# A change to a kernel

A Trainium2 kernel in raw Bass. Each change is traced through the code before it is run; then its result is given, and at the end why.

## The inputs

From the reference program:

~~~python
kernel_name = 'mk_gnn_resnorm_d4_gnn_r32_3bca52'
~~~

The reference program's inputs, by name, type and shape:

~~~text
x: float32 [3125, 128]
src: int32 [100000]
dst: int32 [100000]
edge_attr_16: float32 [100000, 16]
edge_attr_32: float32 [100000, 32]
edge_type_9: int32 [100000]
L0_gnn_Wl1: float32 [128, 128]
L0_gnn_bl1: float32 [128]
L0_gnn_Wr1: float32 [128, 128]
L0_gnn_Wl2: float32 [128, 128]
L0_gnn_bl2: float32 [128]
L0_gnn_Wr2: float32 [128, 128]
L1_gnn_W_msg: float32 [128, 128]
L1_gnn_b_msg: float32 [128]
L1_gnn_edge_embed: float32 [9, 128]
L1_gnn_W_ih: float32 [384, 128]
L1_gnn_W_hh: float32 [384, 128]
L1_gnn_b_ih: float32 [384]
L1_gnn_b_hh: float32 [384]
L2_gnn_vn_emb: float32 [1, 128]
L2_gnn_conv_edge_w: float32 [3, 16, 128]
L2_gnn_conv_edge_b: float32 [3, 128]
L2_gnn_conv_w1: float32 [3, 128, 256]
L2_gnn_conv_b1: float32 [3, 256]
L2_gnn_conv_w2: float32 [3, 256, 128]
L2_gnn_conv_b2: float32 [3, 128]
L2_gnn_bn_gamma: float32 [3, 128]
L2_gnn_bn_beta: float32 [3, 128]
L2_gnn_vn_w1: float32 [2, 128, 256]
L2_gnn_vn_b1: float32 [2, 256]
L2_gnn_vn_g1: float32 [2, 256]
L2_gnn_vn_be1: float32 [2, 256]
L2_gnn_vn_w2: float32 [2, 256, 128]
L2_gnn_vn_b2: float32 [2, 128]
L2_gnn_vn_g2: float32 [2, 128]
L2_gnn_vn_be2: float32 [2, 128]
L3_gnn_Wl0: float32 [128, 128]
L3_gnn_bl0: float32 [128]
L3_gnn_Wr0: float32 [128, 128]
L3_gnn_br0: float32 [128]
L3_gnn_We0: float32 [32, 128]
L3_gnn_att0: float32 [4, 32]
L3_gnn_b0: float32 [128]
L3_gnn_g0: float32 [128]
L3_gnn_be0: float32 [128]
L3_gnn_Wl1: float32 [128, 128]
L3_gnn_bl1: float32 [128]
L3_gnn_Wr1: float32 [128, 128]
L3_gnn_br1: float32 [128]
L3_gnn_We1: float32 [32, 128]
L3_gnn_att1: float32 [4, 32]
L3_gnn_b1: float32 [128]
L3_gnn_g1: float32 [128]
L3_gnn_be1: float32 [128]
L3_gnn_Wl2: float32 [128, 128]
L3_gnn_bl2: float32 [128]
L3_gnn_Wr2: float32 [128, 128]
L3_gnn_br2: float32 [128]
L3_gnn_We2: float32 [32, 128]
L3_gnn_att2: float32 [1, 128]
L3_gnn_b2: float32 [128]
L3_gnn_g2: float32 [128]
L3_gnn_be2: float32 [128]
~~~

## The kernel

This version passes the check below. Parts that the changes do not touch are left out, as marked.

~~~python
import concourse.bass as bass
from concourse import mybir
from contextlib import ExitStack
F32, I32 = mybir.dt.float32, mybir.dt.int32
ALU, ACT, AX = mybir.AluOpType, mybir.ActivationFunctionType, mybir.AxisListType
P = 128
D = 128
N, E = 3125, 100000
TILES = -(-N // P)
NP = TILES * P
CH = 4
GE = CH * P
# ... lines 13 to 19 left out
NSP = STEPS + 12
BF16, F16 = mybir.dt.bfloat16, mybir.dt.float16
TYPES = 9
# ... lines 23 to 26 left out
COLS = [(a, min(512, NP - a)) for a in range(0, NP, 512)]
DVE_SHARE, ACT_SHARE = 72, 96
AHEAD = 7
HALF = NP // 2
COUNTED = NP + TYPES + 1
BLOCKS = [range(4 * b, min(4 * b + 4, TILES)) for b in range(-(-TILES // 4))]
BANKS = len(BLOCKS)
# ... lines 34 to 39 left out
def stages():
    whole = lambda *names: [(*n, False) for n in names]
    pieces = lambda *names: [(*n, True) for n in names]
    def norm(name):
        return pieces(("dve", f"{name} norm stats"), ("act", f"{name} norm root"), ("dve", f"{name} norm out"))
    yield from whole(("pool", "constants"), ("dve", "step tables 1"), ("pe", "sum of tile ends"),
# ... lines 46 to 51 stand in the diff
        yield from pieces(("pe", f"sage {l} neighbours"), ("dve", f"sage {l} mean"), ("pe", f"sage {l} self"),
                          ("dve", f"sage {l} add"), ("act", f"sage {l} relu"))
        if l == 2:
            yield from norm("sage")
        yield from pieces(("pe", f"sage {l} transpose"), ("act", f"sage {l} transposed"))
    yield from whole(("dve", "gru edges"))
    yield from pieces(("pe", "gru messages"), ("act", "gru messages out"), ("pe", "gru r"), ("act", "gru r gate"),
# ... lines 59 to 61 left out
    yield from norm("gru")
    yield from pieces(("pe", "gru transpose"), ("act", "gru transposed"))
    for l in range(3):
        yield from pieces(("pe", f"gin {l} rows"), ("act", f"gin {l} rows out"))
        yield from whole(("dve", f"gin {l} edges"))
        if l < 2:
            yield from whole(("pe", f"gin {l} virtual up"), ("act", f"gin {l} virtual up out"),
                             ("pe", f"gin {l} virtual down"), ("act", f"gin {l} virtual down out"),
                             ("dve", f"gin {l} virtual node"))
        yield from pieces(("dve", f"gin {l} add"), ("pe", f"gin {l} up 0"), ("act", f"gin {l} up 0 out"),
                          ("pe", f"gin {l} up 1"), ("act", f"gin {l} up 1 out"), ("pe", f"gin {l} down"),
                          ("act", f"gin {l} down out"), ("dve", f"gin {l} residual"))
    yield from pieces(("pe", "gin transpose"))
    yield from norm("gin")
    for l in range(3):
        yield from pieces(("pe", f"gat {l} transpose"), ("act", f"gat {l} transposed"), ("pe", f"gat {l} left"),
# ... lines 78 to 81 left out
        yield from whole(("dve", f"gat {l} edges"))
        yield from norm(f"gat {l}")
    yield from pieces(("dve", "gat 2 affine"), ("act", "gat 2 relu"))
    yield from norm("last")
ORDER = list(stages())
ENGINE = {name: engine for engine, name, _ in ORDER}
TURNS = {name: sum(not s[2] for s in ORDER[:k]) for k, (_, name, _) in enumerate(ORDER)}
PIECES = {name: sum(s[2] for s in ORDER[:k]) for k, (_, name, _) in enumerate(ORDER)}
def build(nc, a, out):
    ctx = ExitStack()
    with ctx:
        def sb(name, shape, dt=F32):
            return ctx.enter_context(nc.sbuf_tensor(name, shape, dt))
        def sem(name):
            return ctx.enter_context(nc.semaphore(name))
        res = sb("res", [P, NP])
        ht = sb("ht", [P, NP])
        agg = sb("agg", [P, NSP * 16])
        hr = sb("hr", [P, NP])
        w1 = sb("w1", [P, NP])
        w2 = sb("w2", [P, NP])
# ... lines 103 to 105 left out
        cnt = xr[0:TYPES + 1, :]
        rdeg = sb("rdeg", [P, TILES])
# ... lines 108 to 113 left out
        ident = sb("ident", [P, P])
        iota_d = sb("iota_d", [P, P])
        iota_t = sb("iota_t", [P, TYPES])
# ... lines 117 to 119 left out
        selcnt = sb("selcnt", [TYPES + 1, 1])
        ends, endi, past_g = hr[:, 2000:2000 + GROUPS], hr[0:TILES - 1, 2200:2200 + GROUPS].bitcast(I32), \
            hr[:, 2400:2400 + GROUPS]
        past, gstep = hr[:, 2600:2600 + NSP], hr[:, 2900:2900 + NSP]
        gl = sb("gl", [P, 1])
        steps_to_end = sb("steps_to_end", [TILES - 1, 1], I32)
        type_counts = sb("type_counts", [P, TILES * (TYPES + 1)])
        node_ids = xr[:, NP:NP + HALF].bitcast(F16)
# ... lines 128 to 134 left out
        dloc = sb("dloc", [P, NSP * CH])
# ... lines 136 to 142 left out
        rows_i = hr[0:CROWS, 0:RW].bitcast(I32)
        rows_f = w2[0:CROWS, 0:RW]
        pen = w2[0:CROWS, RW:2 * RW]
        arena = sb("rows_and_onehots", [P, 2 * RING * CH * D])
        Gall = arena[:, 0:RING * CH * D]
        G = [Gall[:, i * CH * D:(i + 1) * CH * D] for i in range(RING)]
        OH = [arena[:, (RING + i) * CH * P:(RING + i + 1) * CH * P] for i in range(RING)]
        TOHB = [sb(f"TOHB{i}", [P, CH, TYPES + 1], BF16) for i in range(2)]
# ... lines 151 to 160 stand in the diff
        ea4 = [hr[:, i * P:(i + 1) * P] for i in range(RING)]
        WT = [hr[:, RING * P + i * CH * 132:RING * P + (i + 1) * CH * 132] for i in range(2)]
        spare = [w[:, k * 512:(k + 1) * 512] for w in (w1, w2) for k in range(6)]
        rows = spare[0:RING]
        OHT, msg, lk = spare[0:RING], spare[RING:RING + 2], spare[RING + 2:RING + 4]
        far = hr[:, 2080:2080 + CH * P]
        OHTB = ([hr[:, 2592 + i * 256:2592 + (i + 1) * 256].bitcast(BF16) for i in range(2)]
# ... lines 168 to 197 left out
        for k in VEC_ROWS:
            n = a[k].shape[1]
            W[k] = sb("r_" + k, [P, n])
            loads.append((W[k][:, :], a[k].to_broadcast([P, n])))
        ps = ctx.enter_context(nc.psum_tensor("ps", [P, 4096], F32))
        def bank(i, n=512, p=P):
            return ps[0:p, 512 * i:512 * i + n]
        table = nc.dram_tensor("node_table", (NP, D), F32, kind="Internal").ap()
        adjacency = nc.dram_tensor("adjacency", (TILES * P, NP), F32, kind="Internal").ap()
        adjacency_t = nc.dram_tensor("adjacency_turned", (TILES * P, NP), F32, kind="Internal").ap()
# ... lines 208 to 210 left out
        turn = sem("turn")
        piece = [sem(f"piece{p}") for p in range(len(COLS))]
        loaded = sem("loaded")
        lists_in = sem("lists_in")
        stored = sem("stored")
        dlink = sem("dlink")
        alink = sem("alink")
        plink = sem("plink")
        fcopy = sem("fcopy")
        n_loads, n_lists = len(loads) + 1, 6
        gathered = [sem(f"gathered{q}") for q in range(RING)]
        edge_rows_in = [sem(f"edge_rows{q}") for q in range(RING)]
# ... lines 223 to 230 stand in the diff
        onehots_stored = [sem(f"onehots_stored{i}") for i in range(2)]
# ... lines 232 to 238 stand in the diff
            d["gathered"], d["gathered before"] = gathered, list(before["gathered"])
            used = [-(-(GROUPS - q) // RING) for q in range(RING)]
            d["landed"], d["passes before"] = groups_landed, len(EDGES)
            before["gathered"] = [b + 16 * CH * k for b, k in zip(before["gathered"], used)]
            d["listed"], d["listed before"] = lists_made, before["listed"]
            before["listed"] += GROUPS // 2 + 1
# ... lines 245 to 259 left out
        def begin(eng, name):
            if TURNS[name]:
                eng.wait_ge(turn, TURNS[name])
            if PIECES[name]:
                for p in range(len(COLS)):
                    eng.wait_ge(piece[p], PIECES[name])
        def by_piece(eng, name):
            assert (name, True) in [s[1:] for s in ORDER]
            eng.wait_ge(turn, TURNS[name])
            for p, (c, w) in enumerate(COLS):
                if PIECES[name]:
                    eng.wait_ge(piece[p], PIECES[name])
                yield p, slice(c, c + w), range(c // P, (c + w) // P)
# ... lines 273 to 277 left out
        def held(eng, semaphore, value):
            if not (isinstance(value, int) and value < 1):
                eng.wait_ge(semaphore, value)
# ... lines 281 to 294 left out
        def columns_of(b):
            return slice(BLOCKS[b][0] * P, (BLOCKS[b][-1] + 1) * P)
        @block.sync
        def _(sp):
            sp.dma_start(src_g[:, 0:CHUNKS], a["src_cols"]).then_inc(lists_in, 16)
            sp.dma_start(endi[:, :], a["dst_ends"].to_broadcast([TILES - 1, GROUPS])).then_inc(lists_in, 16)
# ... lines 301 to 303 left out
            sp.dma_start(res[:, :].rearrange("p (t f) -> p t f", f=D),
# ... lines 305 to 313 left out
            def store_turned(s, u):
                row = s * P if isinstance(s, int) else sp.snap(s * P)
                held(sp, onehots_copied, s + 1)
                for to, staged in ((onehots32, turned32), (onehots16, turned16)):
                    sp.dma_start(to[bass.ds(row, P), :], staged[u % 2]).then_inc(onehots_stored[u % 2], 16)
            def edge_rows(S, l_at, depth, parts, then=None):
                sp.wait_ge(stored, IN_TABLE[l_at])
                def load(s, u):
                    g = sp.value_load(group_i[0:1, bass.ds(s, 1)], min_val=0, max_val=GROUPS - 1)
                    held(sp, S["projected"], s - depth + 1)
                    if "scanned" in S:
                        held(sp, S["scanned"], s - depth + 1)
# ... lines 326 to 330 left out
                with sp.Fori(1, NSG // RING) as j:
                    for u in range(RING):
                        load(j * RING + u, u)
            sp.wait_ge(turn, TURNS["step order"] + 1)
            pen_dst = pen_rows.rearrange("(p k h c) e -> h p k (c e)", k=2, h=4, c=CH)
            for h in range(4):
# ... lines 337 to 357 stand in the diff
                    i = k * TILES + t
                    held(sp, summed_up, TILES + i - len(ADJ) + 1 if i >= len(ADJ) else 0)
                    sp.dma_start(ADJ[i % len(ADJ)], adjacency_t[t * P:(t + 1) * P, :]).then_inc(counts_in[i % len(ADJ)], 16)
            for l in range(3):
                store(f"gin {l} rows out", hr, table)
                def gin_parts(g, u, s, l=l):
                    sp.dma_start(ea1[u % 4][0:64, :], a["ea16"][bass.ds(g * 64, 64), :]).then_inc(GIN[l]["edge_data"][u], 16)
# ... lines 365 to 374 left out
            for l in range(3):
                store(f"gat {l} left out", hr, table)
                H = HEADS[l]
                begin(sp, f"gat {l} edges")
# ... lines 379 to 381 left out
                def gat_parts(g, u, s, l=l, H=H):
                    sp.dma_start(ea4[u][:, :], a["ea32"][bass.ds(g * P, P), :]).then_inc(GAT[l]["edge_data"][u], 16)
                    sp.dma_start(pn[u][0:CH * H, :],
                                 pen_rows[bass.ds(g * 16, CH * H), :]).then_inc(GAT[l]["edge_data"][u], 16)
                    for of, to in ((onehots16, OHTB[u % 4]), (onehots32, OHT[u])):
                        sp.dma_start(to, of[bass.ds(s * P, P), :]).then_inc(GAT[l]["edge_data"][u], 16)
                edge_rows(GAT[l], f"gat {l} edges", 4, gat_parts)
            for p, (c, w) in enumerate(COLS):
                sp.wait_ge(piece[p], PIECES["last norm out"] + 1)
                if c + w <= N:
                    sp.dma_start(out[c:c + w].rearrange("(t p) f -> p t f", p=P),
                                 res[:, c:c + w].rearrange("p (t f) -> p t f", f=D)).then_inc(stored, 16)
                else:
                    assert w == P
                    sp.dma_start(out[c:N], res[0:N - c, c:c + w]).then_inc(stored, 16)
            sp.wait_ge(stored, IN_TABLE["gat 2 edges"] + 16 * len(COLS))
        @block.gpsimd
        def _(pool):
            n = 0
            def link(ins):
                nonlocal n
                n += 1
                ins.then_inc(plink, 1)
                pool.wait_ge(plink, n)
            for m in (ident, ones, selcnt):
# ... lines 407 to 416 left out
            link(pool.affine_select(out=ident[:, :], in_=ident[:, :], compare_op=ALU.not_equal, fill=1.0, base=0,
                                    pattern=[[-1, P]], channel_multiplier=1))
            link(pool.affine_select(out=selcnt[:, :], in_=selcnt[:, :], compare_op=ALU.not_equal, fill=1.0, base=-TYPES,
                                    pattern=[[0, 1]], channel_multiplier=1))
            exact = dict(allow_small_or_imprecise_dtypes=True)
            pool.iota(iota_d[:, :], [[1, P]], base=0, channel_multiplier=0, **exact)
            pool.iota(iota_t[:, :], [[1, TYPES]], base=0, channel_multiplier=0, **exact)
            pool.iota(iota_s[:, :], [[1, NSP]], base=0, channel_multiplier=0, **exact)
            pool.iota(node_ids, [[1, NP]], base=-HALF, channel_multiplier=0, **exact)
            pool.iota(pcol[:, 0:1], [[0, 1]], base=0, channel_multiplier=1, **exact)
            pool.iota(pcol[:, 1:2], [[0, 1]], base=P, channel_multiplier=P, **exact).then_inc(turn, 1)
            def order_fields(s):
                g = pool.value_load(group_i[0:1, bass.ds(s, 1)], min_val=0, max_val=GROUPS - 1)
                pool.tensor_copy(fields[:, bass.ds(s * 16, 16)], packed[:, bass.ds(g * 16, 16)]).then_inc(fcopy, 1)
            pool.wait_ge(turn, TURNS["step order"])
# ... lines 432 to 443 stand in the diff
                    pool.tensor_copy(idx8[slot][:, :], src_g[:, bass.ds(k * 2 * CH, 2 * CH)]).then_inc(S["listed"], 1)
                def fetch_rows(slot, part, S=S):
                    for i in range(part * CH, (part + 1) * CH):
                        q = (2 * slot + part) % RING
                        pool.indirect_dma_start(
                            out=G[q][:, (i % CH) * D:(i % CH + 1) * D], out_offset=None, in_=table[:, :],
                            in_offset=bass.IndirectOffsetOnAxis(ap=idx8[slot][:, i:i + 1], axis=0),
# ... lines 451 to 457 left out
                def fetch_groups(k, slot, S=S, list_rows=list_rows, fetch_rows=fetch_rows, announce=announce):
                    if not (isinstance(k, int) and k < RING // 2):
                        done = pool.value_load(taken_i[0:1, bass.ds(k * 2 + (1 - RING), 1)], min_val=1, max_val=STEPS)
# ... lines 461 to 479 left out
        def _(act):
            n = 0
            def stage(name):
                assert ENGINE[name] == "act"
                begin(act, name)
# ... lines 485 to 491 left out
            def out_of_psum(name, dst, func=ACT.Copy, **more):
                for p, cs, _ in pieces(name):
                    if func == ACT.Copy:
                        act.copy(dst[:, cs], ps[:, cs]).then_inc(piece[p], 1)
                    else:
                        act.activation(dst[:, cs], ps[:, cs], func, **more).then_inc(piece[p], 1)
            def order_fields(s):
                g = act.value_load(group_i[0:1, bass.ds(s, 1)], min_val=0, max_val=GROUPS - 1)
                act.copy(fields[:, bass.ds(s * 16, 16)], packed[:, bass.ds(g * 16, 16)]).then_inc(fcopy, 1)
            act.wait_ge(turn, TURNS["step order"])
            with act.Fori(0, ACT_SHARE // 8) as j:
                for k in range(8):
                    order_fields(j * 8 + (DVE_SHARE + k))
            begin(act, "adjacency")
            act.sem_inc(bank_copied, PARTS)
            for t in range(TILES):
# ... lines 508 to 514 stand in the diff
                    act.wait_ge(bank_counted, steps * PARTS + (b + 1))
                    act.copy(totals[t % 2][:, cs], counted).then_inc(bank_copied, 1)
            out_of_psum("x transposed", ht)
            begin(act, "type counts out")
            for c, w in COLS:
                m = act.copy(cnt[:, c:c + w], ps[0:TYPES + 1, c:c + w])
# ... lines 521 to 535 stand in the diff
                    root_of("sage norm root")
                out_of_psum(f"sage {l} transposed", ht)
            out_of_psum("gru messages out", w2)
            out_of_psum("gru r gate", w1, ACT.Sigmoid, bias=gbias[:, 0:1])
            for p, cs, _ in pieces("gru n"):
                act.activation(w1[:, cs], w1[:, cs], ACT.Tanh, bias=W["col_L1_gnn_b_ih"][:, 2:3]).then_inc(piece[p], 1)
            out_of_psum("gru z gate", w2, ACT.Sigmoid, bias=gbias[:, 1:2])
            root_of("gru norm root")
            out_of_psum("gru transposed", ht, ACT.Identity, bias=vn[:, 0:1])
            for l in range(3):
                out_of_psum(f"gin {l} rows out", hr)
                S = GIN[l]
                begin(act, f"gin {l} edges")
# ... lines 549 to 551 left out
                def copy_turned(s, u):
                    act.wait_ge(onehots_turned, s + 1)
                    held(act, onehots_stored[u % 2], (s - u % 2) * 16)
                    act.copy(turned32[u % 2], bank(4 + u % 2))
                    act.copy(turned16[u % 2], bank(4 + u % 2)).then_inc(onehots_copied, 1)
# ... lines 557 to 566 left out
                if l < 2:
                    stage(f"gin {l} virtual up out")
                    for k in range(2):
                        v = act.activation(vm[:, k:k + 1], ps[:, 512 * k:512 * k + 1], ACT.Relu,
                                           scale=vs1[:, 2 * l + k:2 * l + k + 1], bias=vb1[:, 2 * l + k:2 * l + k + 1])
                    v.then_inc(turn, 1)
                    stage(f"gin {l} virtual down out")
                    act.activation(vt[:, :], ps[:, 0:1], ACT.Relu, scale=vs2[:, l:l + 1],
                                   bias=vb2[:, l:l + 1]).then_inc(turn, 1)
                for k in range(2):
                    out_of_psum(f"gin {l} up {k} out", w2 if k == 0 else hr, ACT.Relu,
# ... lines 578 to 581 left out
            for l in range(3):
# ... lines 583 to 590 left out
                for k in range(3):
                    for p, cs, ts in pieces(f"gat {l} right part {k}"):
                        act.copy(right_parts[:, k, ts.start:ts.stop],
                                 w1[:, cs].rearrange("p (t f) -> p t f", f=D)).then_inc(piece[p], 1)
                begin(act, f"gat {l} edges")
                act.wait_ge(stored, IN_TABLE[f"gat {l} edges"])
                def body(s, u, S=S, H=H, C=C, KH=CH * H):
                    if on(s):
# ... lines 599 to 604 left out
                        act.activation(bank(0, KH), fall[:, 0:KH], ACT.Exp, scale=-1.0)
                        act.activation(wt[:, :, C], fall[:, 0:KH], ACT.Exp, scale=-1.0).then_inc(S["weight"], 1)
                    if on(s + 2):
                        act.wait_ge(S["seg_max"], s + 3)
                        act.copy(segout[u % 2][:, 0:CH * (H + 1)], bank(5, CH * (H + 1))).then_inc(S["seg_out"], 1)
                    held(act, S["onehot"], s + AHEAD)
                    for c in range(CH):
                        act.activation(far[:, c * P:(c + 1) * P], iota_d[:, :], ACT.Abs, scale=-1.0,
                                       bias=dloc[:, bass.ds((s + AHEAD) * CH + c, 1)]).then_inc(S["far"], 1)
                    act.wait_ge(S["far"], (s + AHEAD + 1) * CH)
                    held(act, S["scattered"], s)
# ... lines 616 to 623 left out
        def _(pe):
            def stage(name):
                assert ENGINE[name] == "pe"
                begin(pe, name)
# ... lines 628 to 630 left out
            def transpose_all(name, x):
                for p, _, ts in pieces(name):
                    for t in ts:
                        m = pe.transpose(ps[:, t * P:(t + 1) * P], x[:, t * P:(t + 1) * P], ident[:, :])
                    m.then_inc(piece[p], 1)
            def rows_of(name, xt, w):
                for p, _, ts in pieces(name):
                    for t in ts:
                        m = pe.matmul(ps[:, t * P:(t + 1) * P], xt[:, t * P:(t + 1) * P], w, start=True, stop=True)
                    m.then_inc(piece[p], 1)
            def features_of(name, *terms):
                for p, cs, _ in pieces(name):
                    for k, (w, x) in enumerate(terms):
                        m = pe.matmul(ps[:, cs], w, x[:, cs], start=(k == 0), stop=(k == len(terms) - 1))
                    m.then_inc(piece[p], 1)
            def scatter(s, u, S):
                if not (isinstance(s, int) and s < 2):
                    pe.wait_ge(S["added"], s - 1)
                for c in range(CH):
                    m = pe.matmul(bank(u % 2, P), rows[u][:, c * D:(c + 1) * D], OH[u][:, c * P:(c + 1) * P],
                                  start=(c == 0), stop=(c == CH - 1))
                return m
            stage("sum of tile ends")
            pe.matmul(bank(1, GROUPS, 1), ones[0:TILES - 1, 0:1], past_g[0:TILES - 1, :], start=True, stop=True)
            pe.matmul(bank(0, NSP), ones[0:TILES - 1, :], past[0:TILES - 1, :], start=True, stop=True).then_inc(turn, 1)
            begin(pe, "adjacency")
            def count_edges(s, u):
                t = pe.value_load(tile_i[0:1, bass.ds(s, 1)], min_val=0, max_val=TILES - 1)
                pe.wait_ge(edge_onehots, s + 1)
                for b in range(PARTS):
                    pe.wait_ge(bank_copied, t * PARTS + (b + 1))
                    for c in range(CH):
                        to = ps[:, columns_of(b)] if b < BANKS else bank(BANKS, TYPES + 1)
                        of = SOH[u % 2][c][:, columns_of(b)] if b < BANKS else TOHB[u % 2][:, c, :]
                        m = pe.matmul(to, TARGETS[u % 2][:, c * P:(c + 1) * P], of,
                                      start=(isinstance(s, int) and s == 0 and c == 0), stop=(c == CH - 1),
                                      skip_group_check=True)
                    m.then_inc(bank_counted, 1)
            pe.sem_inc(bank_counted, PARTS)
            walk(pe, count_edges, rounds=2)
# ... lines 671 to 689 stand in the diff
                    m = pe.matmul(to, x[:, j * P:(j + 1) * P], adj[:, j * P:(j + 1) * P],
                                  start=(j == 0), stop=(j == TILES - 1))
                m.then_inc(summed_up, 1)
            turn_tile(0)
            for t in range(TILES):
                if t + 1 < TILES:
# ... lines 696 to 702 stand in the diff
                    i = SUMS.index(name) * TILES + t
                    pe.wait_ge(counts_in[i % len(ADJ)], 16 * (i // len(ADJ) + 1) + FIRST_IN[i % len(ADJ)])
                    pe.wait_ge(sums_out, TILES + i - 3)
                    sum_tile(bank(i % 4, P), x, ADJ[i % len(ADJ)])
            for l in (1, 2):
                if l == 2:
                    sum_rows("sage 2 edges", hr)
                rows_of(f"sage {l} neighbours", agg, W[f"L0_gnn_Wl{l}"][:, :])
                rows_of(f"sage {l} self", ht, W[f"L0_gnn_Wr{l}"][:, :])
                transpose_all(f"sage {l} transpose", hr if l == 1 else res)
            sum_rows("gru edges", res)
            Wih, Whh = ([W[f"L1_gnn_W_{v}h"][:, k * D:(k + 1) * D] for k in range(3)] for v in "ih")
            features_of("gru messages", (W["L1_gnn_W_msg"][:, :], agg), (W["L1_aug"][:, :], cnt))
            features_of("gru r", (Wih[0], w2), (Whh[0], ht))
            features_of("gru hn", (Whh[2], ht))
            features_of("gru in", (Wih[2], w2))
            features_of("gru z", (Wih[1], w2), (Whh[1], ht))
            transpose_all("gru state rows", hr)
            transpose_all("gru transpose", res)
            for l in range(3):
                transpose_all(f"gin {l} rows", ht)
                S = GIN[l]
                begin(pe, f"gin {l} edges")
                def project(s, u, S=S, l=l):
# ... lines 727 to 729 left out
                    pe.matmul(bank(2 + u % 2), ea1[u % 4][:, :], W["L2_conv_edge"][:, l * CH * D:(l + 1) * CH * D],
                              start=True, stop=True).then_inc(S["projected"], 1)
                project(0, 0)
                def body(s, u, S=S, project=project, turns=l == 0):
# ... lines 734 to 737 left out
                    if turns:
                        held(pe, onehots_copied, s - 1)
                        for c in range(CH):
                            m = pe.transpose(bank(4 + u % 2)[:, c * P:(c + 1) * P], OH[u][:, c * P:(c + 1) * P], ident[:, :])
                        m.then_inc(onehots_turned, 1)
                walk(pe, body, rounds=13)
                if l < 2:
                    stage(f"gin {l} virtual up")
                    for k in range(2):
                        m = pe.matmul(ps[:, 512 * k:512 * k + 1], W["L2_gnn_vn_w1"][:, (2 * l + k) * D:(2 * l + k + 1) * D],
                                      vsum[:, :], start=True, stop=True)
                    m.then_inc(turn, 1)
                    stage(f"gin {l} virtual down")
                    for k in range(2):
                        m = pe.matmul(ps[:, 0:1], W["L2_gnn_vn_w2"][:, (2 * l + k) * D:(2 * l + k + 1) * D],
                                      vm[:, k:k + 1], start=(k == 0), stop=(k == 1))
                    m.then_inc(turn, 1)
# ... lines 755 to 758 left out
                features_of(f"gin {l} down", (down[0], w2), (down[1], hr))
            transpose_all("gin transpose", w1)
            for l in range(3):
# ... lines 762 to 765 left out
                transpose_all(f"gat {l} transpose", res if l == 0 else w1)
                rows_of(f"gat {l} left", ht, W[f"L3_gnn_Wl{l}"][:, :])
                rows_of(f"gat {l} right", ht, W[f"L3_gnn_Wr{l}"][:, :])
                begin(pe, f"gat {l} edges")
                term = [bank(1), bank(2)]
                score_t, scan_back, seg_max = bank(3, P, KH), bank(4, KH + CH), bank(5, CH * (H + 1))
                max_of_edge, sums = bank(6, KH), bank(7, H * (C + 1))
                def project(s, u, S=S, l=l):
                    t = pe.value_load(tile_i[0:1, bass.ds(s, 1)], min_val=0, max_val=TILES - 1)
                    right = [xrb[:, bass.ds(t * (3 * D) + k * D, D)] for k in range(3)]
                    pe.wait_ge(S["edge_data"][u], rows_landed(s, u, S))
                    held(pe, S["attended"], s - 1)
# ... lines 778 to 783 left out
                def sum_weighted(s, u, S=S, H=H, C=C):
                    pe.wait_ge(S["weighted"], s + 1)
                    held(pe, S["added"], s)
# ... lines 787 to 791 left out
                def body(s, u, S=S, H=H, C=C, KH=KH, project=project, sum_weighted=sum_weighted):
# ... lines 793 to 800 left out
                    if on(s + 2):
                        pe.wait_ge(S["scanned"], s + 3)
                        pe.matmul(scan_back, scanned[0:KH + CH, :], ident[0:KH + CH, 0:KH + CH], start=True,
# ... lines 804 to 815 left out
                    if on(s + 3):
                        pe.wait_ge(S["score"], s + 4)
                        pe.transpose(score_t, score[(u + 3) % 4][:, 0:KH], ident[:, :]).then_inc(S["score_t"], 1)
# ... lines 819 to 821 left out
        def _(dve):
            n = 0
            def link(ins):
                nonlocal n
                n += 1
                ins.then_inc(dlink, 1)
                dve.wait_ge(dlink, n)
            def stage(name):
                assert ENGINE[name] == "dve"
                begin(dve, name)
# ... lines 832 to 836 left out
            def per_row(name, n):
                return W[name][:, None, :].to_broadcast([P, n, D])
# ... lines 839 to 845 left out
            def norm_out(name, dst, x):
                for p, _, ts in pieces(name):
                    link(dve.reciprocal(rstd[:, ts.start:ts.stop], root[:, ts.start:ts.stop]))
                    for t in ts:
                        ins = dve.tensor_scalar(dst[:, t * D:(t + 1) * D], x[:, t * D:(t + 1) * D], st[:, t, 0:1],
                                                rstd[:, t:t + 1], ALU.subtract, ALU.mult)
                    ins.then_inc(piece[p], 1)
            targets = bank(7, P)
            def one_hot(s, u, S):
                dve.tensor_tensor(OH[u][:, :].rearrange("p (c d) -> p c d", d=P),
                                  dloc[:, bass.ds(s * CH, CH)][:, :, None].to_broadcast([P, CH, P]),
                                  targets[:, None, :].to_broadcast([P, CH, P]), ALU.is_equal).then_inc(S["onehot"], 1)
            def finish(S):
# ... lines 859 to 863 left out
                dve.sem_inc(turn, 1)
            stage("step tables 1")
            dve.wait_ge(lists_in, 16 * n_lists)
            link(dve.tensor_copy(ends[0:TILES - 1, :], endi[:, :]))
            link(dve.tensor_scalar(pcol[:, 2:3], pcol[:, 0:1], float(P - 1), None, ALU.is_equal))
# ... lines 869 to 874 left out
            dve.tensor_scalar(past[0:TILES - 1, :], iota_s[0:TILES - 1, :], gl[0:TILES - 1, 0:1], None,
                              ALU.is_gt).then_inc(turn, 1)
            stage("step tables 2")
            link(dve.tensor_copy(tstep[:, :], bank(0, NSP)))
            link(dve.tensor_tensor(gstep[:, :], iota_s[:, :], tstep[:, :], ALU.subtract))
# ... lines 880 to 886 left out
            link(dve.tensor_tensor(taken_g[:, :], bank(1, GROUPS, 1), iota_s[0:1, 0:GROUPS], ALU.add))
# ... lines 888 to 891 left out
            dve.tensor_scalar(pk[:, 0], chunks(src_g[:, 0:CHUNKS]), float(HALF), None, ALU.subtract)
# ... lines 893 to 897 left out
            dve.tensor_scalar(pk[:, 3], pk[:, 3], 0.0, float(TYPES - 1), ALU.max, ALU.min).then_inc(turn, 1)
            dve.wait_ge(turn, TURNS["step order"])
            def order_fields(s):
                g = dve.value_load(group_i[0:1, bass.ds(s, 1)], min_val=0, max_val=GROUPS - 1)
                dve.tensor_copy(fields[:, bass.ds(s * 16, 16)], packed[:, bass.ds(g * 16, 16)]).then_inc(fcopy, 1)
# ... lines 903 to 910 left out
            link(dve.tensor_tensor(stepped(dloc), fview[:, :, 1], tstep[:, :, None].to_broadcast([P, NSP, CH]),
                                   ALU.subtract))
# ... lines 913 to 915 left out
            link(dve.tensor_tensor(pv[:, :, 1:P], rv[:, :, 1:P], rv[:, :, 0:P - 1], ALU.is_equal))
            link(dve.tensor_scalar(pv[:, :, 1:P], pv[:, :, 1:P], 1.0, BIG, ALU.subtract, ALU.mult))
# ... lines 918 to 927 left out
                link(dve.tensor_scalar(scale[:, :], V[g][:, :], INV, None, ALU.mult))
                link(dve.tensor_tensor(bias[:, :], V[b][:, :], scale[:, :], ALU.mult))
                link(dve.tensor_tensor(bias[:, :], bias[:, :], V[be][:, :], ALU.add))
            link(dve.tensor_tensor(gbias[:, :], V_gru[0][:, 0:2], V_gru[1][:, 0:2], ALU.add))
            dve.tensor_copy(vn[:, :], V["vn_emb"][:, :]).then_inc(turn, 1)
            stage("adjacency")
# ... lines 934 to 942 stand in the diff
                for c in range(CH):
                    m = dve.tensor_scalar(SOH[u % 2][c], node_ids, fields[:, bass.ds(s * 16 + c, 1)], None, ALU.is_equal)
                m.then_inc(edge_onehots, 1)
# ... lines 946 to 955 stand in the diff
                dve.wait_ge(sums_out, first + TILES)
                dve.sem_inc(turn, 1)
            def add_sums(s, u, S):
                t = dve.value_load(tile_i[0:1, bass.ds(s, 1)], min_val=0, max_val=TILES - 1)
                if not (isinstance(s, int) and s < 1):
                    dve.wait_ge(S["added"], s)
# ... lines 962 to 970 stand in the diff
                for p, _, ts in pieces(f"sage {l} mean"):
                    for t in ts:
                        cs = slice(t * D, (t + 1) * D)
                        ins = dve.scalar_tensor_tensor(out=w1[:, cs], in0=ps[:, cs], scalar=rdeg[:, t:t + 1],
                                                       in1=W[f"L0_gnn_bl{l}"][:, :], op0=ALU.mult, op1=ALU.add)
                    ins.then_inc(piece[p], 1)
                for p, cs, _ in pieces(f"sage {l} add"):
                    dve.tensor_tensor(w1[:, cs], w1[:, cs], ps[:, cs], ALU.add).then_inc(piece[p], 1)
            for p, cs, ts in pieces("sage norm stats"):
                link(dve.tensor_tensor(w1[:, cs], hr[:, cs], res[:, cs], ALU.add))
                row_stats(p, ts, w1)
            norm_out("sage norm out", res, w1)
            sums_of("gru edges")
            for p, cs, _ in pieces("gru hn gated"):
                dve.scalar_tensor_tensor(out=w1[:, cs], in0=ps[:, cs], scalar=V_gru[1][:, 2:3], in1=w1[:, cs],
                                         op0=ALU.add, op1=ALU.mult).then_inc(piece[p], 1)
            for p, cs, _ in pieces("gru in add"):
                dve.tensor_tensor(w1[:, cs], w1[:, cs], ps[:, cs], ALU.add).then_inc(piece[p], 1)
            for p, cs, _ in pieces("gru state"):
                link(dve.tensor_tensor(hr[:, cs], ht[:, cs], w1[:, cs], ALU.subtract))
                link(dve.tensor_tensor(hr[:, cs], hr[:, cs], w2[:, cs], ALU.mult))
                dve.tensor_tensor(hr[:, cs], hr[:, cs], w1[:, cs], ALU.add).then_inc(piece[p], 1)
            for p, cs, ts in pieces("gru norm stats"):
                link(dve.tensor_tensor(w1[:, cs], ps[:, cs], res[:, cs], ALU.add))
                row_stats(p, ts, w1)
            norm_out("gru norm out", res, w1)
            for l in range(3):
                S = GIN[l]
                stage(f"gin {l} edges")
                link(dve.memset(agg[:, 0:NP], 0.0))
                link(dve.tensor_copy(targets, iota_d[:, :]))
# ... lines 1002 to 1004 left out
                def add_term(s, u, S=S):
                    need = dve.value_load(need_i[0:1, bass.ds(s, 1)], min_val=1, max_val=GROUPS)
                    at = dve.value_load(slot_i[0:1, bass.ds(s, 1)], min_val=0, max_val=(RING - 1) * CH * D)
                    dve.wait_ge(S["landed"], need + S["passes before"] * GROUPS)
                    dve.wait_ge(S["projected"], s + 1)
                    dve.tensor_tensor(rows[u], Gall[:, bass.ds(at, CH * D)], bank(2 + u % 2),
# ... lines 1011 to 1023 left out
                if l < 2:
                    stage(f"gin {l} virtual node")
                    dve.tensor_tensor(vn[:, :], vn[:, :], vt[:, :], ALU.add).then_inc(turn, 1)
# ... lines 1027 to 1034 left out
            for p, cs, ts in pieces("gin norm stats"):
                link(dve.tensor_tensor(w1[:, cs], ps[:, cs], res[:, cs], ALU.add))
                row_stats(p, ts, w1)
            norm_out("gin norm out", res, w1)
            slot_of = [dve.alloc_register(f"slot_of_step{u}") for u in range(RING)]
            tile_of = [dve.alloc_register(f"tile_of_step{u}") for u in range(RING)]
            for l in range(3):
# ... lines 1042 to 1046 left out
                for p, cs, ts in pieces(f"gat {l} left out"):
                    dve.tensor_tensor(tiled(hr[:, cs]), tiled(ps[:, cs]), per_row(f"L3_gnn_bl{l}", len(ts)),
                                      ALU.add).then_inc(piece[p], 1)
                for p, cs, ts in pieces(f"gat {l} right out"):
                    dve.tensor_tensor(tiled(w1[:, cs]), tiled(ps[:, cs]), per_row(f"L3_gnn_br{l}", len(ts)),
                                      ALU.add).then_inc(piece[p], 1)
                for k in (1, 2):
                    for p, cs, ts in pieces(f"gat {l} right rest {k}"):
                        dve.tensor_tensor(tiled(w1[:, cs]), tiled(w1[:, cs]),
                                          right_parts[:, k - 1, ts.start:ts.stop], ALU.subtract).then_inc(piece[p], 1)
                stage(f"gat {l} edges")
# ... lines 1058 to 1060 left out
                term = [bank(1), bank(2)]
                score_t, scan_back, seg_max = bank(3, P, KH), bank(4, KH + CH), bank(5, CH * (H + 1))
                max_of_edge, sums = bank(6, KH), bank(7, HC)
                att = W[f"L3_gnn_att{l}"]
                def load_tile(s, u):
                    dve.reg_load(tile_of[u], tile_i[0:1, bass.ds(s, 1)])
# ... lines 1067 to 1086 left out
                def max_drop(s, u):
                    dve.wait_ge(S["new_max"], s + 1)
                    dve.tensor_tensor(mdif[u % 2][:, 0:H], tile_max[0], mnew[:, 0:H],
                                      ALU.subtract).then_inc(S["max_drop"], 1)
# ... lines 1091 to 1114 left out
                def attend(s, u):
                    dve.wait_ge(S["leaky"], s + 1)
                    dve.tensor_tensor(lk[u % 2].rearrange("p (c f) -> p c f", f=D),
                                      term[u % 2].rearrange("p (c f) -> p c f", f=D), att[:, None, :].to_broadcast([P, CH, D]), ALU.mult).then_inc(S["attended"], 1)
# ... lines 1119 to 1123 left out
                def below_max(s, u):
                    dve.wait_ge(S["max_of_edge"], s + 1)
                    dve.tensor_tensor(by_chunk(delta[:, 0:KH]), by_chunk(score[u % 4][:, 0:KH], True),
                                      by_chunk(max_of_edge), ALU.subtract).then_inc(S["delta"], 1)
                def seg_rhs(s, u):
                    lst = last[:, bass.ds(s * CH, CH)]
                    dve.wait_ge(S["scan_back"], s + 1)
                    dve.tensor_tensor(by_chunk(segrhs[:, 0:CH * (H + 1)]), by_chunk(scan_back, True),
                                      lst[:, :, None].to_broadcast([P, CH, H + 1]), ALU.mult).then_inc(S["seg_rhs"], 1)
# ... lines 1133 to 1144 left out
                def weigh(s, u):
                    dve.wait_ge(S["weight"], s + 1)
                    wt = WT[u % 2][:, 0:KH * (C + 1)].rearrange("p (k c) -> p k c", c=C + 1)
                    dve.tensor_tensor(wt[:, :, 0:C],
                                      rows_of_step(u).rearrange("p (k c) -> p k c", c=C),
                                      bank(0, KH)[:, :, None].to_broadcast([P, KH, C]), ALU.mult).then_inc(S["weighted"], 1)
# ... lines 1151 to 1249 left out
~~~

## The check

Each version is built for the chip and then run in the instruction-level simulator with its race detector on. The run must end, and the outputs must be finite and agree with the reference within bounds. A version can fail by a data race, a semaphore race, a deadlock, NaN or inf, wrong values, a read of memory that it has not written, or a refusal by the build. The simulator fills memory that was never written with NaN and refuses most reads of bytes that still belong to an earlier tile.

## Change 1, to the kernel above

~~~diff
--- before.py
+++ after.py
@@ -46,6 +46,7 @@
                      ("dve", "step tables 2"))
     yield from whole(("dve", "step order"), ("dve", "adjacency"))
     yield from pieces(("pe", "transpose x"), ("act", "x transposed"))
+    yield from whole(("dve", "type differences"))
     yield from whole(("pe", "type counts"), ("act", "type counts out"))
     for l in (1, 2):
         yield from whole(("dve", f"sage {l} edges"))
@@ -151,10 +152,10 @@
         SOH = [[x[:, i * HALF:(i + 1) * HALF].bitcast(BF16) for x in (w1, w2) for i in range(2)],
                [x[:, i * HALF:(i + 1) * HALF].bitcast(BF16) for x in (hr, ht) for i in range(2)]]
         TARGETS = [xr[:, i * CH * P // 2:(i + 1) * CH * P // 2].bitcast(BF16) for i in range(2)]
-        local_ids = node_ids[:, HALF:HALF + P]
         totals = [arena[:, i * COUNTED:(i + 1) * COUNTED] for i in range(2)]
-        by_target = [w1[:, :], w2[:, :]]
-        by_source = [arena[:, 0:NP], arena[:, NP:2 * NP], hr[:, :]]
+        by_target = [w1[:, :], w2[:, :], hr[:, :]]
+        by_source = [arena[:, 0:NP], arena[:, NP:2 * NP]]
+        types_of_tile = hr[:, 0:TILES * (TYPES + 1)]
         ADJ = [w1[:, :], w2[:, :], arena[:, 0:NP], arena[:, NP:2 * NP]]
         ea1 = [sb(f"ea1{i}", [65, P]) for i in range(4)]
         pn = [sb(f"pn{i}", [16, P]) for i in range(RING)]
@@ -223,8 +224,10 @@
         pairs_begun = sem("pairs_begun")
         lists_made, groups_landed = sem("lists_made"), sem("groups_landed")
         edge_onehots, bank_counted = sem("edge_onehots"), sem("bank_counted")
-        bank_copied, tile_counted, counts_out = sem("bank_copied"), sem("tile_counted"), sem("counts_out")
-        blocks_turned, blocks_copied, turned_stored = sem("blocks_turned"), sem("blocks_copied"), sem("turned_stored")
+        bank_copied = sem("bank_copied")
+        counts_out = [sem(f"counts_out{i}") for i in range(2)]
+        blocks_apart, blocks_turned, blocks_copied = sem("blocks_apart"), sem("blocks_turned"), sem("blocks_copied")
+        turned_stored = [sem(f"turned_stored{i}") for i in range(2)]
         counts_in = [sem(f"counts_in{i}") for i in range(len(ADJ))]
         summed_up, sums_out = sem("summed_up"), sem("sums_out")
         onehots_turned, onehots_copied = sem("onehots_turned"), sem("onehots_copied")
@@ -232,7 +235,8 @@
         ALL_STORED = [32 * (STEPS // 2 + NSG - STEPS), 32 * (STEPS // 2)]
         PARTS = BANKS + 1
         FLUSH = 32
-        FIRST_IN = [16 * len(range(i, TILES, 2)) if i < 2 else 0 for i in range(len(ADJ))]
+        TILES_OF = [len(range(i, TILES, 2)) for i in range(2)]
+        FIRST_IN = [16 * len(range(i, TILES, 3)) if i < 3 else 0 for i in range(len(ADJ))]
         before = dict(rows=0, listed=0, gathered=[0] * RING)
         def sems(name, *kinds, rows=0):
             d = {k: sem(f"{name}_{k}") for k in ("onehot", "scattered", "added", *kinds)}
@@ -337,21 +341,25 @@
                 sp.dma_start(pen_dst[h], pen.rearrange("p (k x) -> p k x", k=2)).then_inc(stored, 16)
             begin(sp, "adjacency")
             for t in range(TILES):
-                counted = totals[(t + 1) % 2]
-                sp.wait_ge(tile_counted, t + 1)
-                sp.dma_start(adjacency[t * P:(t + 1) * P, :], counted[:, 0:NP]).then_inc(counts_out, 16)
+                counted = totals[t % 2]
+                sp.wait_ge(bank_copied, PARTS * (t + 2))
+                sp.dma_start(adjacency[t * P:(t + 1) * P, :], counted[:, 0:NP]).then_inc(counts_out[t % 2], 16)
                 sp.dma_start(type_counts[:, t * (TYPES + 1):(t + 1) * (TYPES + 1)],
-                             counted[:, NP:COUNTED]).then_inc(counts_out, 16)
+                             counted[:, NP:COUNTED]).then_inc(counts_out[t % 2], 16)
             begin(sp, "sage 1 edges")
-            sp.wait_ge(counts_out, FLUSH * TILES)
-            for t in range(TILES + 1):
-                if t < TILES:
-                    held(sp, blocks_turned, BANKS * (t - 1))
-                    sp.dma_start(by_target[t % 2], adjacency[t * P:(t + 1) * P, :]).then_inc(counts_in[t % 2], 16)
-                if t > 0:
-                    sp.wait_ge(blocks_copied, BANKS * t)
-                    sp.dma_start(adjacency_t[(t - 1) * P:t * P, :], by_source[(t - 1) % 3]).then_inc(turned_stored, 16)
-            sp.wait_ge(turned_stored, 16 * TILES)
+            for i in range(2):
+                sp.wait_ge(counts_out[i], FLUSH * TILES_OF[i])
+            for t in range(-2, TILES):
+                if t + 2 < TILES:
+                    if t >= 1:
+                        sp.wait_ge(blocks_turned, BANKS * (t + 1))
+                    sp.dma_start(by_target[(t + 2) % 3],
+                                 adjacency[(t + 2) * P:(t + 3) * P, :]).then_inc(counts_in[(t + 2) % 3], 16)
+                if t >= 0:
+                    sp.wait_ge(blocks_copied, BANKS * (t + 1))
+                    sp.dma_start(adjacency_t[t * P:(t + 1) * P, :], by_source[t % 2]).then_inc(turned_stored[t % 2], 16)
+            for i in range(2):
+                sp.wait_ge(turned_stored[i], 16 * TILES_OF[i])
             for k, name in enumerate(SUMS):
                 begin(sp, name)
                 for t in range(TILES):
@@ -432,12 +440,6 @@
             with pool.Fori(0, (NSP - DVE_SHARE - ACT_SHARE) // 8) as j:
                 for i in range(8):
                     order_fields(j * 8 + (DVE_SHARE + ACT_SHARE + i))
-            begin(pool, "adjacency")
-            link(pool.memset(totals[1], 0.0))
-            for t in range(TILES):
-                old, new = totals[(t + 1) % 2], totals[t % 2]
-                pool.wait_ge(bank_copied, PARTS * (t + 2))
-                pool.tensor_tensor(old, new, old, ALU.subtract).then_inc(tile_counted, 1)
             for S, name in zip(ALL, EDGES):
                 pool.wait_ge(stored, IN_TABLE[name])
                 def list_rows(k, slot, S=S):
@@ -508,7 +510,7 @@
                 steps = STEPS
                 if t < TILES - 1:
                     steps = act.value_load(steps_to_end[t:t + 1, 0:1], min_val=1, max_val=STEPS)
-                held(act, counts_out, FLUSH * t)
+                held(act, counts_out[t % 2], FLUSH * (t // 2))
                 for b in range(PARTS):
                     cs = columns_of(b) if b < BANKS else slice(NP, COUNTED)
                     counted = ps[:, cs] if b < BANKS else bank(BANKS, TYPES + 1)
@@ -521,15 +523,16 @@
             m.then_inc(turn, 1)
             begin(act, "sage 1 edges")
             for t in range(TILES):
-                if t >= 3:
-                    act.wait_ge(turned_stored, 16 * (t - 2))
-                    act.wait_ge(summed_up, t - 2)
+                if t >= 2:
+                    act.wait_ge(turned_stored[t % 2], 16 * (t // 2))
+                    act.wait_ge(summed_up, t - 1)
                 for b in range(BANKS):
                     act.wait_ge(blocks_turned, BANKS * t + b + 1)
-                    act.copy(by_source[t % 3][:, columns_of(b)], ps[:, columns_of(b)]).then_inc(blocks_copied, 1)
+                    act.copy(by_source[t % 2][:, columns_of(b)], ps[:, columns_of(b)]).then_inc(blocks_copied, 1)
             for l in (1, 2):
                 if l == 1:
-                    act.wait_ge(turned_stored, 16 * TILES)
+                    for i in range(2):
+                        act.wait_ge(turned_stored[i], 16 * TILES_OF[i])
                 for p, cs, _ in pieces(f"sage {l} relu"):
                     act.activation(hr[:, cs], w1[:, cs], ACT.Relu).then_inc(piece[p], 1)
                 if l == 2:
@@ -671,19 +674,21 @@
             pe.wait_ge(loaded, 16 * n_loads)
             transpose_all("transpose x", res)
             stage("type counts")
-            pe.wait_ge(counts_out, FLUSH * TILES)
             for t in range(TILES):
                 m = pe.transpose(ps[0:TYPES + 1, t * P:(t + 1) * P],
-                                 type_counts[:, t * (TYPES + 1):(t + 1) * (TYPES + 1)], ident[:, :])
+                                 types_of_tile[:, t * (TYPES + 1):(t + 1) * (TYPES + 1)], ident[:, :])
             m.then_inc(turn, 1)
             begin(pe, "sage 1 edges")
             def turn_tile(t):
-                pe.wait_ge(counts_in[t % 2], 16 * (t // 2 + 1))
+                if t == 0:
+                    pe.wait_ge(counts_in[0], 16)
                 for b in range(BANKS):
                     if t:
+                        pe.wait_ge(blocks_apart, BANKS * (t - 1) + b + 1)
                         pe.wait_ge(blocks_copied, BANKS * (t - 1) + b + 1)
+                    counted = by_target[max(t - 1, 0) % 3]
                     for j in BLOCKS[b]:
-                        m = pe.transpose(ps[:, j * P:(j + 1) * P], by_target[t % 2][:, j * P:(j + 1) * P], ident[:, :])
+                        m = pe.transpose(ps[:, j * P:(j + 1) * P], counted[:, j * P:(j + 1) * P], ident[:, :])
                     m.then_inc(blocks_turned, 1)
             def sum_tile(to, x, adj):
                 for j in range(TILES):
@@ -696,7 +701,7 @@
                     turn_tile(t + 1)
                 pe.wait_ge(blocks_copied, BANKS * (t + 1))
                 held(pe, sums_out, t)
-                sum_tile(bank(BANKS, P), res, by_source[t % 3])
+                sum_tile(bank(BANKS, P), res, by_source[t % 2])
             def sum_rows(name, x):
                 begin(pe, name)
                 for t in range(TILES):
@@ -934,9 +939,9 @@
             dve.wait_ge(stored, STORES)
             def edge_onehots_of(s, u):
                 held(dve, bank_counted, s * PARTS)
-                for c in range(CH):
-                    dve.tensor_scalar(TARGETS[u % 2][:, c * P:(c + 1) * P], local_ids, dloc[:, bass.ds(s * CH + c, 1)], None,
-                                      ALU.is_equal)
+                dve.tensor_tensor(TARGETS[u % 2].rearrange("p (c d) -> p c d", d=P),
+                                  dloc[:, bass.ds(s * CH, CH)][:, :, None].to_broadcast([P, CH, P]),
+                                  iota_d[:, None, :].to_broadcast([P, CH, P]), ALU.is_equal)
                 dve.tensor_tensor(TOHB[u % 2][:, :, 0:TYPES],
                                   fields[:, bass.ds(s * 16 + 12, CH)][:, :, None].to_broadcast([P, CH, TYPES]),
                                   iota_t[:, None, :].to_broadcast([P, CH, TYPES]), ALU.is_equal)
@@ -946,10 +951,26 @@
             walk(dve, edge_onehots_of, rounds=2)
             dve.wait_ge(bank_copied, PARTS * (TILES + 1))
             dve.sem_inc(turn, 1)
+            def tell_apart(t):
+                total, last_total = by_target[t % 3], by_target[(t - 1) % 3]
+                dve.wait_ge(counts_in[t % 3], 16 * (t // 3 + 1))
+                if t == 1:
+                    dve.wait_ge(counts_in[0], 16)
+                    dve.wait_ge(blocks_turned, BANKS)
+                for b in range(BANKS):
+                    cs = columns_of(b)
+                    dve.tensor_tensor(last_total[:, cs], total[:, cs], last_total[:, cs],
+                                      ALU.subtract).then_inc(blocks_apart, 1)
             def sums_of(name):
                 stage(name)
                 first = 0 if name not in SUMS else TILES * (1 + SUMS.index(name))
+                if not first:
+                    tell_apart(1)
                 for t in range(TILES):
+                    if not first and t + 2 < TILES:
+                        if t:
+                            dve.wait_ge(blocks_apart, BANKS * (t + 1))
+                        tell_apart(t + 2)
                     dve.wait_ge(summed_up, first + t + 1)
                     summed = bank((first + t - TILES) % 4, P) if first else bank(BANKS, P)
                     dve.tensor_copy(agg[:, t * P:(t + 1) * P], summed).then_inc(sums_out, 1)
@@ -962,9 +983,16 @@
                 dve.wait_ge(S["scattered"], s + 1)
                 w = agg[:, bass.ds(t * P, P)]
                 dve.tensor_tensor(w, w, bank(u % 2, P), ALU.add).then_inc(S["added"], 1)
-            dve.wait_ge(counts_out, FLUSH * TILES)
-            link(dve.tensor_scalar(rdeg[:, :], type_counts[:, :].rearrange("p (t k) -> p t k", k=TYPES + 1)[:, :, TYPES], 1.0,
-                                   None, ALU.max))
+            stage("type differences")
+            for i in range(2):
+                dve.wait_ge(counts_out[i], FLUSH * TILES_OF[i])
+            T1 = TYPES + 1
+            dve.tensor_copy(types_of_tile[:, 0:T1], type_counts[:, 0:T1])
+            link(dve.tensor_tensor(types_of_tile[:, T1:TILES * T1], type_counts[:, T1:TILES * T1],
+                                   type_counts[:, 0:(TILES - 1) * T1], ALU.subtract))
+            dve.tensor_scalar(rdeg[:, :], types_of_tile.rearrange("p (t k) -> p t k", k=T1)[:, :, TYPES], 1.0,
+                              None, ALU.max).then_inc(turn, 1)
+            dve.wait_ge(turn, TURNS["type differences"] + 1)
             link(dve.reciprocal(rdeg[:, :], rdeg[:, :]))
             for l in (1, 2):
                 sums_of(f"sage {l} edges")
~~~

### Trace

1. Hunks in diff order.
 - Stages: a whole DVE stage "type differences" is added before "type counts".
 - Buffers: `local_ids` goes; `by_target` becomes w1, w2, hr; `by_source` becomes two arena slices; `types_of_tile` is hr[:, 0:250].
 - Semaphores: `tile_counted` goes, `blocks_apart` comes, `counts_out` and `turned_stored` become pairs. `FIRST_IN` counts tiles modulo 3.
 - SP: stores running totals straight from `totals[t % 2]`, and has a new load/store loop for "sage 1 edges".
 - Pool: its per-tile subtraction is removed.
 - ACT: parity waits, two `by_source` slots.
 - PE: transposes `types_of_tile`; `turn_tile` follows `blocks_apart`.
 - DVE: TARGETS by one `tensor_tensor`, `tell_apart`, the new stage.

2. Constants. TILES = 25, NP = 3200, BANKS = 7 (the last block has one tile), PARTS = 8, COUNTED = 3210. `TILES_OF` = [13, 12]. `FIRST_IN` = [144, 128, 128, 0].

3. Running totals. `count_edges` uses `start` only at step 0, so PSUM holds totals over all earlier tiles. ACT begins with `act.sem_inc(bank_copied, PARTS)`, so after tile t the value is 8(t+2), which is what SP awaits. Before tile t ACT awaits `counts_out[t % 2]` at 32(t//2): tiles 0 and 1 nothing, tile 2 32, tile 24 384. Two DMAs of 16 per tile make 32, and the next pair of that parity is issued only after this tile's copies. Each wait therefore needs every increment issued, so the Trainium skill's warning on DMAs sharing a semaphore, in its DMA page, does not bite. The removed `memset(totals[1])` fed only the removed subtraction.

4. Removed Pool waits. Pool no longer begins "adjacency". Its next wait is `stored` at `IN_TABLE[name]`, for a table written by the gin stages, much later than adjacency. The gathers into the arena stay behind it.

5. TARGETS. Output [P, 4, 128] BF16 fills the 512 elements. `local_ids` held -1600+1600+k = k; `iota_d` holds k. `one_hot` uses the same broadcast form. All operands are in SBUF on all partitions; the values are the same, and `m.then_inc(edge_onehots, 1)` still follows on the same FIFO engine.

6. "type differences". Its begin waits for adjacency's turn and both x pieces. hr was SOH of the odd steps; DVE had waited `bank_copied` at 8·26, so the matmuls reading hr are over. `counts_out` at 416 and 384 covers all `type_counts` DMAs. The first `tensor_copy` has no link: can the later `tensor_scalar` read columns 0..9 too early? The linked `tensor_tensor` lies between them on the FIFO, and its completion is awaited; an intervening DVE op with a completion wait removes the stale read. Reciprocal of rdeg follows a wait on the `tensor_scalar`'s own turn increment. PE can add to `turn` only after that increment, so no other increment meets the wait.

7. Type transposes. PE's `stage("type counts")` waits that turn, so 250 columns of hr are complete. The first hr overwrite is the tile 2 load, after "type counts out".

8. First trips of the turning loop. SP at t=-2, -1, 0 loads totals 0, 1, 2 into w1, w2, hr, with the third ahead of any wait on turning. PE turns tile 0 from w1 after `counts_in[0]` 16. `tell_apart(1)` awaits counts_in[1] 16, counts_in[0] 16 and `blocks_turned` 7, then writes w1 = total1 - total0. `turn_tile(1)` awaits `blocks_apart` 1..7 and reads by_target[0] = w1. `tell_apart(2)` writes w2 = total2 - total1, and `turn_tile(2)` reads by_target[1]. The indices agree.

9. Slot reuse. SP at t=1 awaits `blocks_turned` 14, then loads total 3 into w1; the last reader of w1 was `turn_tile(1)`. In general the load of t+2 goes into slot (t-1)%3, where difference t lay, after 7(t+1) turned blocks. A middle trip, t=10: total 12 into slot 0, awaiting 77; `turn_tile(10)` read slot 9%3 = 0. The last, t=22: total 24 into w1 after 161. `tell_apart(24)` awaits counts_in[0] at 144, the nine loads.

10. Does the guard `if t:` leave `tell_apart(2)` unsafe? At t=0 no `blocks_apart` wait separates it from `tell_apart(1)`, which read w2 as `total`; `tell_apart(2)` then writes w2. This is write after read on one engine, seven instructions apart for each block. The Trainium skill calls VectorE strict FIFO and says the next unwaited op does not start until the pipe empties; the stale cases it lists are reads after writes. No DVE-written byte is read here: w2 came from the DMA, whose `counts_in[1]` was awaited. The earlier read has consumed its input long before. Only a detector stricter than engine order would object.

11. PSUM and `by_source`. `turn_tile(t)` block b awaits `blocks_copied` 7(t-1)+b+1, so ACT has emptied the bank. ACT for tile 2 awaits `turned_stored[0]` 16 and `summed_up` 1: store and sum of tile 0 are over before arena slot 0 is rewritten. Tile 24 awaits 192 and 23, which match twelve even stores and tiles 0..22. Sums use bank 7, apart from banks 0..6.

12. Deadlock? PE in trip t needs differences t+1, made by DVE at the start of trip t-1, after `summed_up` t-1, which PE gave in trip t-2. That difference needs total t+1, loaded at SP trip t-1 after `turn_tile(t-1)` and after copies of tile t-2. ACT tile t needs sum t-2. Each of these requirements leads back to an earlier PE trip. At the end, t=23 and 24 skip `tell_apart`; `turn_tile(24)` needs blocks_apart 168 = 24·7, which are all made.

13. Afterwards. SP awaits `turned_stored` 208 and 192 before reading `adjacency_t`. Later ADJ waits add `FIRST_IN`: counts_in[2] starts from 128, matching eight hr loads. The sage relu writes hr only after the sums stage's turn, which follows all transposes through sums, `summed_up` and `sums_out`.

14. Semaphores grow by two in total; the full count rests on lines left out. No SBUF tensor is added.

15. The riskiest access is the write of w2 in `tell_apart(2)` without a wait. The slot rotation is closed by `sp.wait_ge(blocks_turned, BANKS * (t + 1))`. The printed lines give the same differences as the removed Pool subtraction, exact in fp32. The forecast is that the version passes, with that one same-engine overlap as the residual doubt.

Verdict before the run: it passes the check (chance of passing: 77 in 100).

### Result

The version passed the check. It also gave the right result on a Trainium2 chip.

## Why change 1 passed

A near version failed with a data race:

~~~text
RaceCondition: Single-core race (core 0)
WRITE(hr) without proper synchronization with prior op READ(hr) which is DVE instruction #1444, but this WRITE is only synchronized with DVE instructions through #1443. The current op is SDMA packets on HWDGE queue of SP (qSPDynamicHW) engines 0,1,2,3,4,5,6,7,8,9,10,11,12,13,14,15 (#118 on engine 0).
[cut]
~~~

From that version to this one:

~~~diff
--- before.py
+++ after.py
@@ -989,9 +989,9 @@
             T1 = TYPES + 1
             dve.tensor_copy(types_of_tile[:, 0:T1], type_counts[:, 0:T1])
-            dve.tensor_tensor(types_of_tile[:, T1:TILES * T1], type_counts[:, T1:TILES * T1],
-                              type_counts[:, 0:(TILES - 1) * T1], ALU.subtract).then_inc(turn, 1)
+            link(dve.tensor_tensor(types_of_tile[:, T1:TILES * T1], type_counts[:, T1:TILES * T1],
+                                   type_counts[:, 0:(TILES - 1) * T1], ALU.subtract))
+            dve.tensor_scalar(rdeg[:, :], types_of_tile.rearrange("p (t k) -> p t k", k=T1)[:, :, TYPES], 1.0,
+                              None, ALU.max).then_inc(turn, 1)
             dve.wait_ge(turn, TURNS["type differences"] + 1)
-            link(dve.tensor_scalar(rdeg[:, :], types_of_tile.rearrange("p (t k) -> p t k", k=T1)[:, :, TYPES], 1.0,
-                                   None, ALU.max))
             link(dve.reciprocal(rdeg[:, :], rdeg[:, :]))
             for l in (1, 2):
~~~

The easiest place to break is the end of "type differences". `types_of_tile` is `hr[:, 0:TILES * (TYPES + 1)]`, and hr is also `by_target[2]`, which SP fills with tile 2 in its trip `t = 0` without any wait on `blocks_turned`. For DVE's work on hr in this stage, all that SP has awaited by then is the count on `turn` in `begin(sp, "sage 1 edges")`; the `piece` and `counts_out` waits count PE, ACT and DMA work.

So the increment on `turn` has to cover DVE's last read of hr. Here it does: the `dve.tensor_scalar(rdeg[:, :], types_of_tile...` ends in `.then_inc(turn, 1)`, and the subtraction before it is closed by `link`.

In the near version the subtraction carried `.then_inc(turn, 1)` and the `tensor_scalar` reading hr came after it. Its own `link` held back only DVE. The message fits: the write by SP's queue is ordered with DVE through #1443, likely the subtraction, while the read is #1444, likely the `tensor_scalar`; the write is likely the tile 2 load. Neither line is named in the message.

The rule comes from the code and the message: a wait on a semaphore orders only what precedes, or is, the instruction that incremented it. In the kernel before the change the source of the `tensor_scalar` into rdeg was `type_counts[:, :]`, a separate tensor, so no such reader of hr existed.

The trace in hindsight. Steps 6 and 7 decided it: step 6 puts the `turn` increment on the `tensor_scalar`, and step 7 sets the tile 2 load as the first overwrite of hr. Step 7 speaks of PE's transposes only and does not name the `tensor_scalar` as a reader of hr that SP must follow, so the decisive pair was closed without being stated. No step's conclusion is false here, but step 10 leaves out half of what it cites: the Trainium skill's VectorE page adds that a next op that is not held starts earlier. The doubt in step 10, the unwaited write of w2 in `tell_apart(2)`, was not reported by the race detector, and the chip run gave the right result. Step 4 rests partly on `IN_TABLE`, whose definition is left out, and the full semaphore count in step 14 likewise.

To carry over. When a stage's scratch lies in a buffer that a later DMA refills, check that the stage's increment covers its last reader of that buffer too, not only its last writer.
